# A change to a kernel

A Trainium2 kernel in raw Bass. Each change is traced through the code before it is run; then its result is given, and at the end why.

## The inputs

From the reference program:

~~~python
kernel_name = 'mk_flamingo_gated_d4_seqx_r8_7474b8'
~~~

The reference program's inputs, by name, type and shape:

~~~text
x: float32 [8, 256, 128]
ctx_1024: float32 [8, 256, 128]
g_xattn: float32 [4]
g_ffn: float32 [4]
L0_xattn_W_lin: float32 [256, 128]
L0_xattn_b_lin: float32 [128]
L0_xattn_W_gate: float32 [256, 128]
L0_xattn_b_gate: float32 [128]
L0_ffn_weight: float32 [128, 128]
L0_ffn_bias: float32 [128]
L0_ffn_lora_A: float32 [8, 8, 128]
L0_ffn_lora_B: float32 [8, 128, 8]
L0_ffn_gate_w: float32 [8, 128]
L0_ffn_gate_b: float32 [8]
L1_ffn_Wg: float32 [8, 128]
L1_ffn_W1: float32 [8, 128, 512]
L1_ffn_b1: float32 [8, 512]
L1_ffn_W2: float32 [8, 512, 128]
L1_ffn_b2: float32 [8, 128]
L2_xattn_ln_l_w: float32 [128]
L2_xattn_ln_l_b: float32 [128]
L2_xattn_ln_c_w: float32 [128]
L2_xattn_ln_c_b: float32 [128]
L2_xattn_Wq: float32 [128, 1024]
L2_xattn_Wkv: float32 [128, 2048]
L2_xattn_Wo: float32 [1024, 128]
L2_xattn_bo: float32 [128]
L2_ffn_w_gate: float32 [352, 128]
L2_ffn_w_up: float32 [352, 128]
L2_ffn_w_down: float32 [128, 352]
L3_xattn_Wq: float32 [128, 128]
L3_xattn_bq: float32 [128]
L3_xattn_Wk: float32 [128, 128]
L3_xattn_bk: float32 [128]
L3_xattn_Wv: float32 [128, 128]
L3_xattn_bv: float32 [128]
L3_ffn_router: float32 [128, 8]
L3_ffn_experts_gate: float32 [8, 128, 64]
L3_ffn_experts_up: float32 [8, 128, 64]
L3_ffn_experts_down: float32 [8, 64, 128]
L3_ffn_shared_gate: float32 [128, 128]
L3_ffn_shared_up: float32 [128, 128]
L3_ffn_shared_down: float32 [128, 128]
~~~

## The kernel

This version passes the check below. Parts that the changes do not touch are left out, as marked.

~~~python
import concourse.bass as bass
from concourse import mybir
from contextlib import ExitStack
def flamingo_gated_kernel(nc, A, out):
    from math import exp
    f32, f16, i32, u32 = mybir.dt.float32, mybir.dt.float16, mybir.dt.int32, mybir.dt.uint32
    ALU, ACT, AX = mybir.AluOpType, mybir.ActivationFunctionType, mybir.AxisListType
    P = D = 128
    B, T = A["x"].shape[0], A["x"].shape[1]
    QT = T // P
    TT = QT
    W = TT * P
    NC = B
    S = 3
    IT = (NC - 2) // S
    E = A["L1_ffn_W1"].shape[0]
    I1 = A["L1_ffn_W1"].shape[2]
    M1 = I1 // P
    R = A["L0_ffn_lora_A"].shape[1]
    HD = 64
    INNER = A["L2_xattn_Wq"].shape[1]
    H2 = INNER // HD
    NJ = H2 // 2
# ... lines 24 to 28 left out
    FB = 16
    ctx = ExitStack()
    with ctx:
        def sb(name, shape, dt):
            return ctx.enter_context(nc.sbuf_tensor(name, shape, dt))
        def sem(name):
            return ctx.enter_context(nc.semaphore(name))
# ... lines 36 to 42 left out
        Wh, Wl = sb("weights_hi", [P, cols], f16), sb("weights_lo", [P, cols], f16)
        def wh(name):
            return Wh[:, at[name][0]:at[name][0] + at[name][1]]
        def wl(name):
            return Wl[:, at[name][0]:at[name][0] + at[name][1]]
# ... lines 48 to 51 left out
        BIAS = sb("bias_rows", [P, bcols], f16)
        def bias(name, lo=0, n=None):
            o = bat[name][0] + lo
            return BIAS[:, o:o + (n or bat[name][1])]
        ONES = sb("ones", [P, P], f16)
        IDENT = sb("identity", [P, P], f32)
        IOTA = sb("iota", [P, E], f32)
        DECAY = sb("decay", [P, T], f32)
        EMAX, EMIN = exp(11.0), exp(-11.0)
        MHALF = sb("minus_half", [P, TT], f32)
        PHALF = sb("plus_half", [P, TT], f32)
        GATE = sb("tanh_gates", [P, 2, 4], f32)
        NV = 6 + E * M1
        VEC = sb("vector_columns", [P, NV], f32)
        XIN = [sb(f"x_in{s}", [P, W], f32) for s in range(S)]
        CTX = [sb(f"ctx{s}", [P, W], f32) for s in range(S)]
# ... lines 68 to 71 left out
        WTh = [sb(f"wT_hi{s}", [P, W], f16) for s in range(S)]
        WTl = [sb(f"wT_lo{s}", [P, W], f16) for s in range(S)]
# ... lines 74 to 79 left out
        STAT = [sb(f"stat{s}", [P, TT, 6], f32) for s in range(S)]
        MV = [sb(f"mean_var{s}", [P, TT, 2], f32) for s in range(S)]
        VE = [sb(f"var_eps{s}", [P, TT], f32) for s in range(S)]
        RSTD = [sb(f"rstd{s}", [P, TT], f32) for s in range(S)]
        LG = [sb(f"logits{s}", [P, TT, E], f32) for s in range(S)]
        MX = [sb(f"top{s}", [P, TT, 8], f32) for s in range(S)]
        IX = [sb(f"top_at{s}", [P, TT, 8], u32) for s in range(S)]
        OH = [sb(f"one_hot{s}", [P, 2, TT, E], f32) for s in range(S)]
        RS = [sb(f"router_small{s}", [P, 8, TT], f32) for s in range(S)]
        G = [sb(f"gates{s}", [P, TT, E], f32) for s in range(S)]
        SM = [sb(f"softmax_small{s}", [P, 8, TT], f32) for s in range(S)]
        QB = W // FB
        AREA_WORDS = cols
        AREA = sb("area", [P, AREA_WORDS], f32)
# ... lines 94 to 109 left out
        STAGE = AREA[:, 0:cols]
        NQ = 2 * K2 * D + I2
        LEAK, EXPA = (sb(n, [P, QT, T], f32)[:, :, :] for n in ("leaky", "exp0"))
        EAh, EAl = (sb(n, [P, QT, T], f16)[:, :, :] for n in ("exp0_hi", "exp0_lo"))
        U1 = E * M1 // 2
        NH = 6
        HF, Hh, Hl = area([NH, 2 * W], f32), area([NH, 2 * W], f16), area([NH, 2 * W], f16)
        top[0] = 0
        NK = 3
# ... lines 119 to 121 left out
        NE, NP = 3 * QT, 3 * QT
        EF = area([NE, 2 * T], f32)
        Ph, Pl = area([NP, 2 * T], f16), area([NP, 2 * T], f16)
        OF = area([2, TT, P], f32)
        OTh, OTl = area([NJ, W], f16), area([NJ, W], f16)
        RC = area([2, 2 * QT], f32)
# ... lines 128 to 131 left out
        FH, FM = area([TT, I2], f32), area([TT, I2], f32)
        FHTh, FHTl = area([K2, W], f16), area([K2, W], f16)
        FA, FS = area([TT, I2 // FB], f32), area([TT, I2 // FB], f32)
        top[0] = late
        AT, AF = area([TT, N3], f32), area([TT, N3], f32)
        A3h, A3l = area([K3, W], f16), area([K3, W], f16)
        BANK = [ctx.enter_context(nc.psum_tensor(f"bank{b}", [P, 512], f32)) for b in range(8)]
        FP4 = 10
        ROUTE_A, ROUTE_B = ("a", "a1", "a2", "a3"), ("b", "b1", "b2", "b3", "b4", "b5")
        def route(n):
            return [(n, k) for k in ROUTE_A + ROUTE_B]
        def ln(n, split=True):
            return [(n, "stat"), (n, "apply")] + [(n, "split")] * split
        EARLY = [("ctx", "a"), ("ctx", "b")] + ln("ln_c") + ln("ln_0a") + [
            ("att0", "score"), ("att0", "norm"), ("att0", "exp"), ("att0", "mix"), ("att0", "turn"), ("gates0", "a"), ("gates0", "b")] \
            + ln("ln_0f") + route("logit0") + [("lora0",), ("base0",)] + ln("ln_1a", False) + [("hadamard1",)] \
            + ln("ln_1f") + route("logit1")
        EXPERTS = [("h", 0), ("h", 1), ("h", 2)]
# ... lines 150 to 152 left out
        HEADS = ln("ln_2a", False) + ln("ln_2b")
        HEADS = [t for n, l in enumerate(HEADS) for t in ([l, ("v", n)] if n < 2 * TT else [l])] + [("kq", 0), ("kq", 1)]
# ... lines 155 to 157 left out
        LATE = ln("ln_2f", False) + [("quant2", k) for k in range(FP4)] + [("quant2", "turn")] + [("gateup2", n) for n in range(TT)] \
            + [("quanth", k) for k in range(FP4)] + [("hT", k) for k in range(K2)] + [("down2",)] + ln("ln_3a") + [
            ("k3",), ("q3",), ("v3",), ("att3", "score"), ("att3", "exp"), ("att3", "turn"), ("out3",)] + ln("ln_3f") + route("logit3") + [("ff3", n) for n in range(TT)] + [("aT", k) for k in range(K3)] + [("down3",)]
        SPLITS = {"ctxT", "ln_c", "ln_0a", "ln_0f", "ln_1f", "ln_2b", "ln_3a", "ln_3f", "wT", "lora0", "v", "kq", "oT",
# ... lines 162 to 185 left out
        def lows(step):
            n, k = step[0], step[-1]
            if n == "w":
                return [("kq", k + 2)] * (k + 2 < NJ) + [("oT", k - 5)] * (0 <= k - 5 < NJ)
            if step == ("gates0", "a"):
                return [("wT",)]
            if step == ("att0", "turn") or n == "kq" and k > 1:
                return []
            return [t for t in tiles(step) if t[0] in SPLITS]
        class Count:
            def __init__(self, per_iteration=0, more=0):
                self.per_iteration, self.more = per_iteration, more
            def __mul__(self, n):
                return Count(self.per_iteration * n, self.more * n)
            def __add__(self, n):
                return Count(self.per_iteration, self.more + n)
        class Registers:
            def __init__(self, eng, i, stood=None):
                self.eng, self.i, self.base, self.used, self.stood = eng, i, {}, 0, stood
                self.ring = [eng.alloc_register(name=f"count{k}") for k in range(16)]
            def __call__(self, n):
                if n.per_iteration not in self.base:
                    r = self.base[n.per_iteration] = self.eng.alloc_register(name=f"base{n.per_iteration}")
                    self.eng.reg_mul(r, self.i, n.per_iteration)
                r = self.ring[self.used % 16]
                self.used += 1
                self.eng.reg_add(r, self.base[n.per_iteration], n.more)
                return r
        number = {}
        def no(eng, n):
            return n if isinstance(n, int) else number[eng](n)
        def stand(eng):
            if eng in number:
                eng.sem_inc(number[eng].stood, 1)
        SHARE = 1.0
        ENGINES = ("tensor", "scalar", "vector", "gpsimd")
# ... lines 222 to 234 left out
        def alike(steps):
            return {e: list(steps) for e in ENGINES}
        def merge(heavy, *chains):
            room = [0]
            for name, _ in heavy:
                room.append(room[-1] + (SHARE if name[0] in ("h", "o") else 1))
            out = {}
            starts = []
            for chain in chains:
                at_, t = [], 0
                for name, c in chain:
                    at_.append(t)
                    t += timing(name)[4]
                starts.append([next(n for n in range(len(heavy)) if room[n + 1] * t > x * room[-1]) for x in at_])
            for n, e in enumerate(ENGINES):
                placed = []
                for m, (chain, start) in enumerate(zip(chains, starts)):
                    latest = 0
                    for k, (step, x) in enumerate(zip(chain, start)):
                        latest = min(len(heavy) - 1, max(latest, x + timing(step[0])[n]))
                        turn = placed[-1][1] + 1 if placed and placed[-1][0] == latest and placed[-1][2] == m else 0
                        placed.append((latest, turn, m, step))
                placed.sort(key=lambda v: v[:3])
                out[e] = []
                for x, h in enumerate(heavy):
                    out[e] += [h] + [v[3] for v in placed if v[0] == x]
            return out
        def then(*orders):
            return {e: [step for o in orders for step in o[e]] for e in ENGINES}
        def steps(names, c):
            return [(n, c) for n in names]
        def slot(c, late=True, early=True):
            return merge(steps(EXPERTS + HEADS, c), *[steps(LATE, c - 1)] * late, *[steps(EARLY, c + 1)] * early)
        HEAVY = {"h", "o", "v", "kq", "s", "av", "oT", "proj2", "ln_2b", "set", "vec"}
        HB = 5
        class Part:
# ... lines 271 to 279 left out
                def number_of(kind, t, s):
                    self.total[kind] += 1
                    self.order[kind, t, s] = self.total[kind]
# ... lines 283 to 299 left out
            def count(self, n0, n, k):
                return Count(n, n0 + k) if self.looped else n0 + k
            def tile_no(self, t, s):
                b, k = self.slot[t, s]
                return self.count(self.n0[b], self.n[b], k)
            def high_no(self, t, s):
                return self.count(self.first["high"], self.total["high"], self.order["high", t, s])
            def low_no(self, t, s):
                return self.count(self.first["low"], self.total["low"], self.order["low", t, s])
            def norm_no(self, name, s):
                return self.count(self.first["norm"], self.total["norm"], self.order["norm", name, s])
            def apply_no(self, name, s):
                return self.count(self.first["apply"], self.total["apply"], self.order["apply", name, s])
            def done_no(self):
                return self.count(self.first["part"], 1, 0)
        ROW_W = ["L0g", "L0b", "lora", "L1g"]
        QUANT_W = ["gate2", "up2", "down2"]
        GROUPS = [("L0x",), ("L1a", "L1b"), ("L2q", "L2kv", "L2o"), ("L3q", "L3k", "L3v", "L3r", "L3gate", "L3up", "L3d")]
        PIECES = []
        for g, names in enumerate(GROUPS):
            a, z = at[names[0]][0], at[names[-1]][0] + at[names[-1]][1]
            while a < z:
                n = min(1024, z - a)
                PIECES.append((g, a, n))
                a += n
        pieces = lambda *gs: [("piece", k) for k, p in enumerate(PIECES) if p[0] in gs]
        opening = [("set", n) for n in ROW_W] + [("vec", 0)] + pieces(0)
        start = then(alike(steps(opening, 0)), merge(steps(EARLY, 0), steps(pieces(1), 0)),
                     merge(steps(EXPERTS, 0), steps(EARLY, 1), steps(pieces(2), 0)),
                     merge(steps(HEADS, 0), steps(pieces(3) + [("fp4", k) for k in range(FP4)] + [("set", n) for n in QUANT_W], 0)))
        first = Part(start)
# ... lines 331 to 333 left out
            def __init__(self, part, c):
                self.s, self.n = c % S, Count(S, c) if part.looped else c
        def run(eng, e, step, stood=None):
            for name, c in first.steps[e]:
                step(first, name, Chunk(first, c))
            with eng.Fori(0, IT) as i:
                number[eng] = Registers(eng, i, stood)
                for name, c in main.steps[e]:
                    step(main, name, Chunk(main, c))
            del number[eng]
            for name, c in last.steps[e]:
                step(last, name, Chunk(last, c))
        group_loaded = [sem(f"weights_loaded{g}") for g in range(len(GROUPS))]
        rows_loaded = sem("rows_loaded")
        x_loaded, ctx_loaded, stored = ([sem(f"{n}{s}") for s in range(S)] for n in ("x_loaded", "ctx_loaded", "x_stored"))
        filled = [sem(f"bank_filled{b}") for b in range(8)]
        split_hi = sem("split_high_ready")
        split_lo = sem("split_low_ready")
        EV = {n: sem(n) for n in (
# ... lines 353 to 355 left out
            "exp0", "exp0_high", "exp0_split", "weighted", "gate_tanhs", "diff0", "diff1", "diff3", "two0", "two1", "two3",
            "lora_scaled", "moe_input", "h_ready", "h_high", "h_low", "p_exp", "p_clipped", "p_high", "p_low", "heads_out",
            "x_quant", "tanh2", "h2_quant", "score_max", "p3_ready", "tanh3", "act3", "pads",
            "rec_copied", "expert_added", "base0_used", "proj2_used", "down2_used", "out3_used", "g2_used", "u2_used", "g3_used",
            "u3_used", "logit1_used", "logit3_used")}
        part_done = sem("part_done")
        pool_stood, pe_stood, dve_stood = sem("pool_stood"), sem("tensor_stood"), sem("vector_stood")
        pool_setup = sem("pool_setup")
        dve_step = sem("vector_step")
        def nth(c, n=1, k=0):
            return c.n * n + (k + 1)
        def nth2(c):
            return Count(16, 16 * (c.n.more // S) + 16) if isinstance(c.n, Count) else 16 * (c.n // S) + 16
        def until_filled(eng, p, t, c):
            b = p.slot[t, c.s][0]
            eng.wait_ge(filled[b], no(eng, p.tile_no(t, c.s)))
            return BANK[b]
        def used(p, t, c):
            n, k = t[0], t[1] if len(t) > 1 else 0
            if n in SPLITS:
                return split_lo, p.low_no(t, c.s)
            if n in ("h", "s", "av", "o"):
                of = {"h": U1, "s": NJ * QT, "av": NJ, "o": E}[n]
                return EV[{"h": "h_ready", "s": "p_exp", "av": "heads_out", "o": "expert_added"}[n]], \
                    nth(c, of, k * QT + t[2] if n == "s" else k)
            if n in ("g2", "u2", "g3", "u3", "sh3"):
                return EV[{"sh3": "act3"}.get(n, n + "_used")], nth(c, TT, k)
            return EV[{"vec": "vec_ready", "recT": "rec_copied", "score0": "leaky_ready", "mix0": "weighted", "gates0": "gate_tanhs",
                       "logit0": "lora_scaled", "s3": "p3_ready", "down3": "x_final"}.get(n, n + "_used")], nth(c)
        def until_drained(eng, p, t, c):
            before = p.before[t, c.s]
            if before:
                signal, n = used(p, before[0], Chunk(p, before[1]))
                eng.wait_ge(signal, no(eng, n))
            elif p is not first:
                eng.wait_ge(part_done, no(eng, p.done_no()))
            return BANK[p.slot[t, c.s][0]]
        def bank(p, t, c):
            return BANK[p.slot[t, c.s][0]]
# ... lines 395 to 399 left out
        def st(name, a=0, n=None):
            o = at[name][0] + a
            return STAGE[:, o:o + (n if n is not None else at[name][1])]
        ROWS_WORDS = 4 * D + D + bcols + NQ + 2 * (NQ // FB)
        ROW_AREA = sb("row_area", [P, ROWS_WORDS], f32)
        wcol = [0]
        def work(rows, n):
            wcol[0] += n
            assert wcol[0] <= ROWS_WORDS
            return ROW_AREA[0:rows, wcol[0] - n:wcol[0]]
        ROWS = work(P, 4 * D)
        VROW = work(NV, D)
        BROW = work(1, bcols)
        QROWS = work(P, NQ)
        QMAX, QSCALE = work(P, NQ // FB), work(P, NQ // FB)
        QMAG = AREA[:, at["L2d"][0] + at["L2d"][1] - NQ:at["L2d"][0] + at["L2d"][1]]
        weight_loads = [[] for _ in GROUPS]
        def wload(dst, src):
            weight_loads[wload.group].append((dst, src))
# ... lines 419 to 443 left out
        row_loads = [
            (ROWS[0:E * R, 0:D], A["L0_ffn_lora_A"].rearrange("e r d -> (e r) d")),
            (ROWS[E * R:E * R + E, 0:D], A["L0_ffn_gate_w"]),
            (ROWS[:, D:2 * D], A["L0_ffn_weight"]),
            (ROWS[:, 2 * D:2 * D + E * R].rearrange("p (e r) -> p e r", e=E), A["L0_ffn_lora_B"].rearrange("e o r -> o e r")),
            (ROWS[0:E, 3 * D:4 * D], A["L1_ffn_Wg"])]
# ... lines 450 to 452 left out
        def brow(name, a, n):
            return BROW[0:1, bat[name][0] + a:bat[name][0] + a + n]
# ... lines 455 to 468 left out
        def _(sp):
            def load(c, s):
                sp.wait_ge(EV["x_in_read"], c + 1)
                sp.dma_start(tok(XIN[s]), x_v[:, bass.ds(c * TT, TT), :]).then_inc(x_loaded[s], 16)
                sp.wait_ge(EV["ctx_read"], c + 1)
                sp.dma_start(tok(CTX[s]), c_v[:, bass.ds(c * TT, TT), :]).then_inc(ctx_loaded[s], 16)
            def store(c, s):
                sp.wait_ge(EV["x_final"], c + 1)
                sp.dma_start(o_v[:, bass.ds(c * TT, TT), :], tok(X[s])).then_inc(stored[s], 16)
# ... lines 478 to 480 left out
            for dst, src in row_loads:
                sp.dma_start(dst, src).then_inc(rows_loaded, 16)
            for g, group in enumerate(weight_loads):
                for dst, src in group:
# ... lines 485 to 492 left out
            for s in range(S):
                sp.wait_ge(stored[s], 16 * (1 + len(range(s, NC, S))))
        DPARTS = [(slice(0, P), slice(0, full * D)), (slice(0, I2 - full * P), slice(full * D, K2 * D))]
        ER = E * R
        CS = N3 - 512
# ... lines 498 to 500 left out
        def _(pool):
            zeros = EV["zeros"]
            nc.gpsimd.memset(QROWS[:, 0:2 * K2 * D], 0.0).then_inc(zeros, 1)
            nc.gpsimd.memset(BROW[:, :], 0.0).then_inc(zeros, 1)
            nc.gpsimd.memset(IDENT[:, :], 0.0).then_inc(pool_setup, 1)
            pool.wait_ge(pool_setup, 1)
            nc.gpsimd.affine_select(out=IDENT[:, :], in_=IDENT[:, :], compare_op=ALU.not_equal, fill=1.0, base=0,
                                    pattern=[[-1, P]], channel_multiplier=1)
# ... lines 509 to 516 left out
            i.then_inc(EV["constants"], 1)
            nc.gpsimd.memset(BIAS[:, :], 0.0).then_inc(zeros, 1)
            nc.gpsimd.memset(V1h[:, :, :, HD:HD + 1], 1.0).then_inc(EV["pads"], 1)
            for n, (g, q) in enumerate((g, q) for g in range(2) for q in (QMh, QMl)):
                pool.wait_ge(EV["pads"], n + 1)
                nc.gpsimd.memset(q[(1 - g) * HD:(2 - g) * HD, :, g * T:(g + 1) * T], 0.0).then_inc(EV["pads"], 1)
            def step(p, name, c):
                s, n, k = c.s, name[0], name[-1]
                if n.startswith("ln_") and k == "stat":
                    pool.wait_ge(EV["var_ready"], no(pool, p.norm_no(n, s)))
                    nc.gpsimd.tensor_tensor(RSTD[s][:, :], VE[s][:, :], MHALF[:, :], ALU.pow).then_inc(EV["rstd_ready"], 1)
                if name == ("att0", "norm"):
                    pool.wait_ge(EV["norm_var"], no(pool, nth(c)))
                    nc.gpsimd.tensor_tensor(SM[s][:, 1, :], SM[s][:, 0, :], PHALF[:, :], ALU.pow).then_inc(EV["norm_root"], 1)
                if n == "h":
                    pool.wait_ge(EV["h_ready"], no(pool, nth(c, U1, k)))
                    stand(pool)
                    nc.gpsimd.tensor_scalar(Hh[:, k % NH, :], HF[:, k % NH, :], 1.0, 0.0, ALU.mult, ALU.add)\
                        .then_inc(EV["h_high"], 1)
                    pool.wait_ge(EV["h_high"], no(pool, nth(c, U1, k)))
                    stand(pool)
                    nc.gpsimd.tensor_tensor(Hl[:, k % NH, :], HF[:, k % NH, :], Hh[:, k % NH, :], ALU.subtract)\
                        .then_inc(EV["h_low"], 1)
                if n == "w" and k < NJ:
                    for u in range(k * QT, (k + 1) * QT):
                        pool.wait_ge(EV["p_clipped"], no(pool, nth(c, NJ * QT, u)))
                        stand(pool)
                        nc.gpsimd.tensor_scalar(Ph[:, u % NP, :], EF[:, u % NE, :], 1.0, 0.0, ALU.mult, ALU.add)\
                            .then_inc(EV["p_high"], 1)
                        pool.wait_ge(EV["p_high"], no(pool, nth(c, NJ * QT, u)))
                        stand(pool)
                        nc.gpsimd.tensor_tensor(Pl[:, u % NP, :], EF[:, u % NE, :], Ph[:, u % NP, :], ALU.subtract)\
                            .then_inc(EV["p_low"], 1)
            run(pool, "gpsimd", step, pool_stood)
        @block.scalar
        def _(act):
            def high(p, t, c, dst, rows=slice(0, P), scale=1.0, src=None, last=True, bias=None):
                b = until_filled(act, p, t, c)
                i = nc.scalar.activation(dst, b[rows, 0:W] if src is None else src(b), ACT.Copy if bias is None else ACT.Identity,
                                         scale=scale, **({} if bias is None else {"bias": bias}))
                if last:
                    i.then_inc(split_hi, 1)
            act.wait_ge(rows_loaded, 16 * len(row_loads))
            nc.scalar.activation(GATE[:, :, :], GATE[:, :, :], ACT.Tanh).then_inc(EV["gate_tanh"], 1)
            act.wait_ge(EV["zeros"], 3)
            nc.scalar.copy(BIAS[0:1, :], BROW[0:1, :]).then_inc(EV["bias_high"], 1)
            def step(p, name, c):
                s, n, k = c.s, name[0], name[-1]
                if n == "set":
# ... lines 566 to 576 left out
                if n == "vec":
                    b = until_filled(act, p, name, c)
                    nc.scalar.copy(VEC[:, :], b[:, 0:NV]).then_inc(EV["vec_ready"], 1)
                    act.wait_ge(EV["vec_ready"], 1)
                if n == "piece":
                    g, a, w = PIECES[k]
                    act.wait_ge(group_loaded[g], 16 * len(weight_loads[g]))
                    nc.scalar.copy(Wh[:, a:a + w], STAGE[:, a:a + w]).then_inc(EV["piece_high"], 1)
                if name == ("ctx", "a"):
                    act.wait_ge(EV["constants"], 1)
                    act.wait_ge(ctx_loaded[s], no(act, nth2(c)))
                    nc.scalar.copy(C1h[s][:, :, 0:D], t3(CTX[s])).then_inc(EV["ctx_high"], 1)
                    b = until_filled(act, p, ("ctxT",), c)
                    nc.scalar.activation(TMP[s][:, :], b[:, 0:W], ACT.Square).then_inc(EV["kv_ready"], 1)
                    high(p, ("ctxT",), c, CTh[s][:, :])
                if name == ("ctx", "b"):
                    b = until_filled(act, p, ("recT",), c)
                    nc.scalar.copy(RTOK[s][:, :], b[:, 0:W]).then_inc(EV["rec_copied"], 1)
                if n in ("ln_0a", "ln_0f", "ln_1f", "ln_3a", "ln_3f") and k == "split":
                    high(p, (n,), c, QTh[s][:, :])
# ... lines 597 to 606 left out
                if name == ("att0", "norm"):
                    act.wait_ge(EV["leaky_ready"], no(act, nth(c)))
                    for j in range(QT):
                        i = nc.scalar.activation(EXPA[:, j, :], LEAK[:, j, :], ACT.Square, accum_out=SM[s][:, 2, j:j + 1])
                    i.then_inc(EV["square_ready"], 1)
                if name == ("att0", "exp"):
                    act.wait_ge(EV["norm_scale"], no(act, nth(c)))
                    for j in range(QT):
                        i = nc.scalar.activation(EXPA[:, j, :], LEAK[:, j, :], ACT.Exp, scale=SM[s][:, 3, j:j + 1])
                    i.then_inc(EV["exp0"], 1)
                    act.wait_ge(EV["exp0"], no(act, nth(c)))
                    nc.scalar.copy(EAh, EXPA).then_inc(EV["exp0_high"], 1)
                if name == ("att0", "turn"):
                    high(p, ("wT",), c, WTh[s][:, :])
                if name == ("gates0", "a"):
                    ps = until_filled(act, p, ("gates0",), c)[:, :].rearrange("p (t c d) -> p t c d", t=TT, c=2)
                    nc.scalar.activation(t3(TMP[s]), ps[:, :, 0, :], ACT.Tanh)
                    nc.scalar.activation(t3(TMP2[s]), ps[:, :, 1, :], ACT.Tanh, scale=0.5).then_inc(EV["gate_tanhs"], 1)
                if n.startswith("logit") and k == "a3":
                    act.wait_ge(EV["diff" + n[-1]], no(act, nth(c)))
                    if n == "logit3":
                        nc.scalar.activation(G[s][:, :, :], LG[s][:, :, :], ACT.Exp)
# ... lines 629 to 631 left out
                if n == "h":
                    act.wait_ge(EV["h_low"], no(act, nth(c, U1, k)))
                    b = until_filled(act, p, ("h", k), c)
                    for i in range(2):
                        m = 2 * k + i
                        z = nc.scalar.activation(HF[:, k % NH, i * W:(i + 1) * W], b[:, i * W:(i + 1) * W], ACT.Gelu,
                                                 bias=VEC[:, 6 + m:7 + m], scale=1.0)
                    z.then_inc(EV["h_ready"], 1)
                if n == "v":
                    h = k % 2
                    high(p, name, c, V1h[:, k // 2, h * H2 // 2:(h + 1) * H2 // 2, 0:HD],
                         src=lambda b: b[:, :].rearrange("p (h d) -> p h d", d=HD))
# ... lines 644 to 649 left out
                if n == "s":
                    for i in range(QT):
                        u = k * QT + i
                        act.wait_ge(EV["p_low"], no(act, nth(c, NJ * QT, u)))
                        ps = until_filled(act, p, ("s", k, i), c)
                        nc.scalar.activation(EF[:, u % NE, :], ps[:, :], ACT.Exp).then_inc(EV["p_exp"], 1)
                if n == "w":
                    if 0 <= k - 4 < NJ:
                        high(p, ("oT", k - 4), c, OTh[:, k - 4, :])
                if name == ("quant2", "turn"):
                    high(p, ("quant2",), c, QTh[s][:, :])
                if n == "gateup2":
                    b = until_filled(act, p, ("g2", k), c)
                    nc.scalar.activation(FM[:, k, :], b[:, 0:I2], ACT.Tanh, scale=0.5).then_inc(EV["tanh2"], 1)
                if n == "hT":
                    r = slice(0, min(P, I2 - k * P))
# ... lines 666 to 670 left out
                if name == ("att3", "exp"):
                    act.wait_ge(EV["score_max"], no(act, nth(c)))
                    ps = bank(p, ("s3",), c)
                    for j in range(QT):
# ... lines 675 to 679 left out
                if n == "ff3":
                    b = until_filled(act, p, ("g3", k), c)
                    nc.scalar.activation(AT[:, k, 0:512], b[:, :], ACT.Tanh, scale=0.5).then_inc(EV["tanh3"], 1)
                    b = until_filled(act, p, ("sh3", k), c)
                    nc.scalar.activation(AT[:, k, 512:N3], b[:, 0:CS], ACT.Tanh, scale=0.5).then_inc(EV["tanh3"], 1)
                if n == "aT":
                    high(p, name, c, A3h[:, k, :])
            run(act, "scalar", step)
        @block.vector
        def _(dve):
            V = nc.vector
            count, made = [0], [None]
            def mark(ins, sm=None, value=None):
                if sm is None:
                    count[0] += 1
                    sm, value = dve_step, count[0]
                ins.then_inc(sm, 1)
                made[0] = (sm, value)
            def settle():
                dve.wait_ge(made[0][0], no(dve, made[0][1]))
            def low(p, t, c, dst, hi, src=None, scale=None, done=True, add=None):
                dve.wait_ge(split_hi, no(dve, p.high_no(t, c.s)))
                b = bank(p, t, c)
                v = b[:, 0:W] if src is None else src(b)
                if scale is not None:
                    i = V.scalar_tensor_tensor(dst, v, scale, hi, ALU.mult, ALU.subtract)
                elif add is not None:
                    i = V.scalar_tensor_tensor(dst, v, add, hi, ALU.add, ALU.subtract)
                else:
                    i = V.tensor_tensor(dst, v, hi, ALU.subtract)
                if done:
                    mark(i, split_lo, p.low_no(t, c.s))
            def fp4(src, n, big, amax, scale):
                v = src.rearrange("p (n f) -> p n f", f=FB)
                m = big.rearrange("p (n f) -> p n f", f=FB)
                wide = lambda t: t.unsqueeze(2).broadcast_to([P, n // FB, FB])
                return [lambda: V.tensor_reduce(amax, v, axis=AX.X, op=ALU.max, apply_absolute_value=True),
                        lambda: V.tensor_scalar(scale, amax, 1.0 / 6.0, 1e-12, ALU.mult, ALU.max),
                        lambda: V.reciprocal(amax, scale),
                        lambda: V.tensor_scalar(amax, amax, 1.0 - 2.0 ** -23, None, ALU.mult),
                        lambda: V.tensor_tensor(v, v, wide(amax), ALU.mult),
                        lambda: V.tensor_scalar(big.bitcast(i32), src.bitcast(i32), 0x7F800000, None, ALU.bitwise_and),
                        lambda: V.tensor_scalar(big, big, 1.0, 1.5 * 2.0 ** 22, ALU.max, ALU.mult),
                        lambda: V.tensor_tensor(src, src, big, ALU.add),
                        lambda: V.tensor_tensor(src, src, big, ALU.subtract),
                        lambda: V.tensor_tensor(v, v, wide(scale), ALU.mult)]
# ... lines 726 to 728 left out
            for s in range(S):
                dve.sem_inc(stored[s], 16)
            mark(V.memset(DECAY[:, :], 0.9)); settle()
            dve.wait_ge(EV["bias_high"], 1)
            mark(V.tensor_tensor(BIAS[32:33, :], BROW[0:1, :], BIAS[0:1, :], ALU.subtract)); settle()
            dve.sem_inc(EV["h_low"], NH)
            dve.wait_ge(rows_loaded, 16 * len(row_loads))
            dve.wait_ge(EV["constants"], 1)
            done = {}
            def keep(key):
                done[key] = made[0]
            def need(*keys):
                for v in dict.fromkeys(done[key] for key in keys if key in done):
                    dve.wait_ge(v[0], no(dve, v[1]))
            def route(p, c, n, k, off, stride, factor, full):
                s, t = c.s, (n,)
                need(("route", s))
                if k == "a":
                    b = until_filled(dve, p, t, c)
                    lg = b[:, 0:TT * stride].rearrange("p (t c) -> p t c", c=stride)[:, :, off:off + E]
                    i = V.tensor_copy(LG[s][:, :, :], lg)
                    mark(i) if n == "logit0" else mark(i, EV[n + "_used"], nth(c))
                if k == "a1":
                    stand(dve)
                    for j in range(TT):
                        i = V.max(MX[s][:, j, :], LG[s][:, j, :])
                    mark(i)
                if k == "a2":
                    for j in range(TT):
                        i = V.max_index(IX[s][:, j, :], MX[s][:, j, :], LG[s][:, j, :])
                    mark(i)
                if k == "a3":
                    if full:
                        mark(V.tensor_tensor(LG[s][:, :, :], LG[s][:, :, :], MX[s][:, :, 0:1].broadcast_to([P, TT, E]), ALU.subtract))
                    mark(V.tensor_tensor(RS[s][:, 0, :], MX[s][:, :, 1], MX[s][:, :, 0], ALU.subtract),
                         EV["diff" + n[-1]], nth(c))
                    mark(V.tensor_tensor(OH[s][:, :, :, :], IOTA[:, :].unsqueeze(1).unsqueeze(1).broadcast_to([P, 2, TT, E]),
                                         IX[s][:, :, 0:2].rearrange("p t j -> p j t").unsqueeze(3).broadcast_to([P, 2, TT, E]),
                                         ALU.is_equal))
                if k == "b":
                    dve.wait_ge(EV["two" + n[-1]], no(dve, nth(c)))
                    if full:
                        mark(V.tensor_reduce(RS[s][:, 2, :], G[s][:, :, :], axis=AX.X, op=ALU.add))
                    else:
                        mark(V.tensor_scalar(RS[s][:, 2, :], RS[s][:, 1, :], 1.0, None, ALU.add))
                if k == "b1":
                    mark(V.reciprocal(RS[s][:, 3, :], RS[s][:, 2, :]))
                if k == "b2":
                    mark(V.tensor_scalar(RS[s][:, 3, :], RS[s][:, 3, :], factor, None, ALU.mult))
                if k == "b3":
                    mark(V.tensor_tensor(RS[s][:, 4, :], RS[s][:, 3, :], RS[s][:, 1, :], ALU.mult))
                if k == "b4":
                    mark(V.tensor_tensor(OH[s][:, :, :, :], OH[s][:, :, :, :],
                                         RS[s][:, 3:5, :].unsqueeze(3).broadcast_to([P, 2, TT, E]), ALU.mult))
                if k == "b5":
                    i = V.tensor_tensor(G[s][:, :, :], OH[s][:, 0, :, :], OH[s][:, 1, :, :], ALU.add)
                    mark(i, EV["moe_input"], nth(c)) if n == "logit1" else mark(i)
                keep(("route", s))
            def add_bank(p, t, c, gate):
                need(("X", c.s))
                b, s = until_filled(dve, p, t, c), c.s
                mark(V.scalar_tensor_tensor(X[s][:, :], b[:, 0:W], gate, X[s][:, :], ALU.mult, ALU.add), *used(p, t, c))
                keep(("X", s))
            gx = lambda l: GATE[:, 0, l:l + 1]
            gf = lambda l: GATE[:, 1, l:l + 1]
            def step(p, name, c):
# ... lines 795 to 811 left out
                if n == "vec":
                    dve.wait_ge(EV["vec_ready"], 1)
                    dve.wait_ge(EV["gate_tanh"], 1)
                if n == "piece":
                    g, a, w = PIECES[k]
                    dve.wait_ge(EV["piece_high"], k + 1)
                    mark(V.tensor_tensor(Wl[:, a:a + w], STAGE[:, a:a + w], Wh[:, a:a + w], ALU.subtract), EV["piece_low"], k + 1)
                if n == "fp4":
                    need("rows")
                    i = fp4(QROWS, NQ, QMAG, QMAX, QSCALE)[k]()
# ... lines 822 to 829 left out
                    low(p, ("ctxT",), c, CTl[s][:, :], CTh[s][:, :])
                if n.startswith("ln_"):
                    src, dst = {"ln_c": (CTX[s], TMP[s]), "ln_0a": (XIN[s], Q[s]), "ln_2b": (Q[s], Q[s])}.get(n, (X[s], Q[s]))
                    if k == "stat":
                        need(*{"ln_c": [], "ln_0a": [], "ln_2b": [("Q", s)]}.get(n, [("X", s)]))
                        if n == "ln_0a":
                            dve.wait_ge(x_loaded[s], no(dve, nth2(c)))
# ... lines 837 to 841 left out
                        mark(i); settle()
                        mark(V.tensor_scalar(VE[s][:, :], MV[s][:, :, 1], 1e-5, None, ALU.add), EV["var_ready"], p.norm_no(n, s))
                    if k == "apply":
                        if n == "ln_c":
                            until_filled(dve, p, ("recT",), c)
                        dve.wait_ge(EV["rstd_ready"], no(dve, p.norm_no(n, s)))
                        if n != "ln_c":
                            need(("Q", s))
# ... lines 850 to 882 left out
                    for j in range(TT):
                        i = V.tensor_scalar(TMP[s][:, j * D:(j + 1) * D], v[:, j, 0:D], SM[s][:, 5, j:j + 1], None, ALU.mult)
                    mark(i, EV["weighted"], nth(c))
                if name == ("gates0", "a"):
                    low(p, ("wT",), c, WTl[s][:, :], WTh[s][:, :])
                if name == ("gates0", "b"):
                    dve.wait_ge(EV["gate_tanhs"], no(dve, nth(c)))
                    need(("Q", s))
# ... lines 891 to 935 left out
                def low_kq(j):
                    low(p, ("kq", j), c, KTl[:, j % NK, :], KTh[:, j % NK, :], done=False)
                    for g in range(2):
                        r = slice(g * HD, (g + 1) * HD)
                        low(p, ("kq", j), c, QMl[r, j % NK, g * T:(g + 1) * T], QMh[r, j % NK, g * T:(g + 1) * T],
                            scale=HD ** -0.5, done=g == 1, src=lambda b: b[r, W:2 * W])
# ... lines 942 to 1031 left out
            def begin_iteration():
                dve.sem_clear(dve_step)
                count[0] = 0
                done.clear()
# ... lines 1036 to 1051 left out
        def _(pe):
            mm = nc.tensor.matmul
            def product(o, ah, al, bh, bl, start=True, stop=True):
                mm(o, ah, bh, start=start, stop=False)
                mm(o, al, bh, start=False, stop=False)
                return mm(o, ah, bl, start=False, stop=stop)
            def fill(i, p, t, c):
                i.then_inc(filled[p.slot[t, c.s][0]], 1)
            def transposes(p, t, c, src, rows=P, n=TT):
                b = until_drained(pe, p, t, c)
                if rows < P:
                    stand(pe)
                for j in range(n):
                    i = nc.tensor.transpose(b[0:rows, j * P:(j + 1) * P], src(j), IDENT[:, :])
                fill(i, p, t, c)
            def turn(p, t, c, parts):
                b = until_drained(pe, p, t, c)
                for o, src, rows in parts:
                    i = nc.tensor.transpose(b[0:src.shape[1], o:o + rows], src, IDENT[0:rows, 0:rows])
                fill(i, p, t, c)
            pe.wait_ge(EV["constants"], 1)
            pe.wait_ge(rows_loaded, 16 * len(row_loads))
            def step(p, name, c):
                s, n, k = c.s, name[0], name[-1]
                if n == "set":
                    if k in QUANT_W:
                        pe.wait_ge(EV["rows_quant"], 1)
                    q = lambda i, j: QROWS[0:min(P, I2 - j * P), (i * K2 + j) * D:(i * K2 + j + 1) * D]
                    tall = lambda i: [(j * P, q(i, j), min(P, I2 - j * P)) for j in range(K2)]
# ... lines 1081 to 1096 left out
                if name == ("att0", "score"):
                    pe.wait_ge(split_lo, no(pe, p.low_no(("ln_0a",), s)))
                    ps = until_drained(pe, p, ("score0",), c)
                    for j in range(QT):
# ... lines 1101 to 1111 left out
                    pe.wait_ge(EV["weighted"], no(pe, nth(c)))
                    transposes(p, ("wT",), c, lambda j: col(TMP[s], j))
                if name == ("gates0", "a"):
                    if not p.looped and p is first:
                        pe.wait_ge(EV["piece_low"], len(pieces(0)))
                    pe.wait_ge(split_lo, no(pe, p.low_no(("wT",), s)))
                    w = lambda t, j: t[:, j * 2 * D:(j + 1) * 2 * D]
                    ps = until_drained(pe, p, ("gates0",), c)
                    for j in range(TT):
# ... lines 1121 to 1125 left out
                if n in ("logit0", "logit1", "logit3") and k == "a":
                    pe.wait_ge(split_lo, no(pe, p.low_no(({"logit0": "ln_0f", "logit1": "ln_1f", "logit3": "ln_3f"}[n],), s)))
                    ps = until_drained(pe, p, (n,), c)
                    w = {"logit0": "L0g", "logit1": "L1g", "logit3": "L3r"}[n]
# ... lines 1130 to 1139 left out
                if n == "base0":
                    pe.wait_ge(split_lo, no(pe, p.low_no(("lora0",), s)))
                    ps = until_drained(pe, p, name, c)
                    for j in range(TT):
# ... lines 1144 to 1149 left out
                if n == "h":
                    if k == 0:
                        pe.wait_ge(EV["moe_input"], no(pe, nth(c)))
                        if p is first:
                            pe.wait_ge(EV["piece_low"], len(pieces(0, 1)))
                    ps = until_drained(pe, p, name, c)
                    for j in range(2):
# ... lines 1157 to 1159 left out
                if n == "o" and k < E:
                    pe.wait_ge(EV["h_low"], no(pe, nth(c, U1, k * M1 // 2 + M1 // 2 - 1) + NH))
                    ps = until_drained(pe, p, name, c)
                    for j in range(TT):
# ... lines 1164 to 1291 left out
_INS = ['x', 'ctx_1024', 'g_xattn', 'g_ffn', 'L0_xattn_W_lin', 'L0_xattn_b_lin', 'L0_xattn_W_gate', 'L0_xattn_b_gate',
# ... lines 1293 to 1298 left out
def kernel(**inputs):
# ... lines 1300 to 1305 left out
    for name in _INS:
        a = _np.ascontiguousarray(inputs[name])
        arrays[f"in_{name}_dram"] = a
        args[name] = nc.dram_tensor(f"in_{name}_dram", a.shape, _mybir.dt.from_np(a.dtype), kind="ExternalInput").ap()
    out = nc.dram_tensor("out_0_dram", arrays["in_x_dram"].shape, _mybir.dt.float32, kind="ExternalOutput").ap()
# ... lines 1311 to 1314 left out
~~~

## The check

Each version is built for the chip and then run in the instruction-level simulator with its race detector on. The run must end, and the outputs must be finite and agree with the reference within bounds. A version can fail by a data race, a semaphore race, a deadlock, NaN or inf, wrong values, a read of memory that it has not written, or a refusal by the build. The simulator fills memory that was never written with NaN and refuses most reads of bytes that still belong to an earlier tile.

## Change 1, to the kernel above

~~~diff
--- before.py
+++ after.py
@@ -142,8 +142,9 @@
             return [(n, k) for k in ROUTE_A + ROUTE_B]
         def ln(n, split=True):
             return [(n, "stat"), (n, "apply")] + [(n, "split")] * split
-        EARLY = [("ctx", "a"), ("ctx", "b")] + ln("ln_c") + ln("ln_0a") + [
-            ("att0", "score"), ("att0", "norm"), ("att0", "exp"), ("att0", "mix"), ("att0", "turn"), ("gates0", "a"), ("gates0", "b")] \
+        EARLY = [("ctx", "a"), ("ctx", "b")] + ln("ln_0a") + [
+            ("att0", "score"), ("att0", "norm"), ("att0", "exp"), ("att0", "mix"), ("att0", "turn")] + ln("ln_c") + [
+            ("gates0", "a"), ("gates0", "b")] \
             + ln("ln_0f") + route("logit0") + [("lora0",), ("base0",)] + ln("ln_1a", False) + [("hadamard1",)] \
             + ln("ln_1f") + route("logit1")
         EXPERTS = [("h", 0), ("h", 1), ("h", 2)]
@@ -187,7 +188,7 @@
             n, k = step[0], step[-1]
             if n == "w":
                 return [("kq", k + 2)] * (k + 2 < NJ) + [("oT", k - 5)] * (0 <= k - 5 < NJ)
-            if step == ("gates0", "a"):
+            if step == ("ln_c", "stat"):
                 return [("wT",)]
             if step == ("att0", "turn") or n == "kq" and k > 1:
                 return []
@@ -319,12 +320,13 @@
         for g, names in enumerate(GROUPS):
             a, z = at[names[0]][0], at[names[-1]][0] + at[names[-1]][1]
             while a < z:
-                n = min(1024, z - a)
+                n = min(512, z - a)
                 PIECES.append((g, a, n))
                 a += n
         pieces = lambda *gs: [("piece", k) for k, p in enumerate(PIECES) if p[0] in gs]
         opening = [("set", n) for n in ROW_W] + [("vec", 0)] + pieces(0)
-        start = then(alike(steps(opening, 0)), merge(steps(EARLY, 0), steps(pieces(1), 0)),
+        n = EARLY.index(("ln_c", "stat"))
+        start = then(alike(steps(EARLY[:n] + opening, 0)), merge(steps(EARLY[n:], 0), steps(pieces(1), 0)),
                      merge(steps(EXPERTS, 0), steps(EARLY, 1), steps(pieces(2), 0)),
                      merge(steps(HEADS, 0), steps(pieces(3) + [("fp4", k) for k in range(FP4)] + [("set", n) for n in QUANT_W], 0)))
         first = Part(start)
@@ -356,7 +358,7 @@
             "exp0", "exp0_high", "exp0_split", "weighted", "gate_tanhs", "diff0", "diff1", "diff3", "two0", "two1", "two3",
             "lora_scaled", "moe_input", "h_ready", "h_high", "h_low", "p_exp", "p_clipped", "p_high", "p_low", "heads_out",
             "x_quant", "tanh2", "h2_quant", "score_max", "p3_ready", "tanh3", "act3", "pads",
-            "rec_copied", "expert_added", "base0_used", "proj2_used", "down2_used", "out3_used", "g2_used", "u2_used", "g3_used",
+            "bias_ready", "rec_copied", "expert_added", "base0_used", "proj2_used", "down2_used", "out3_used", "g2_used", "u2_used", "g3_used",
             "u3_used", "logit1_used", "logit3_used")}
         part_done = sem("part_done")
         pool_stood, pe_stood, dve_stood = sem("pool_stood"), sem("tensor_stood"), sem("vector_stood")
@@ -522,6 +524,11 @@
                 nc.gpsimd.memset(q[(1 - g) * HD:(2 - g) * HD, :, g * T:(g + 1) * T], 0.0).then_inc(EV["pads"], 1)
             def step(p, name, c):
                 s, n, k = c.s, name[0], name[-1]
+                if n == "piece":
+                    g, a, w = PIECES[k]
+                    pool.wait_ge(EV["piece_high"], k + 1)
+                    nc.gpsimd.tensor_tensor(Wl[:, a:a + w], STAGE[:, a:a + w], Wh[:, a:a + w], ALU.subtract)\
+                        .then_inc(EV["piece_low"], 1)
                 if n.startswith("ln_") and k == "stat":
                     pool.wait_ge(EV["var_ready"], no(pool, p.norm_no(n, s)))
                     nc.gpsimd.tensor_tensor(RSTD[s][:, :], VE[s][:, :], MHALF[:, :], ALU.pow).then_inc(EV["rstd_ready"], 1)
@@ -529,20 +536,12 @@
                     pool.wait_ge(EV["norm_var"], no(pool, nth(c)))
                     nc.gpsimd.tensor_tensor(SM[s][:, 1, :], SM[s][:, 0, :], PHALF[:, :], ALU.pow).then_inc(EV["norm_root"], 1)
                 if n == "h":
-                    pool.wait_ge(EV["h_ready"], no(pool, nth(c, U1, k)))
-                    stand(pool)
-                    nc.gpsimd.tensor_scalar(Hh[:, k % NH, :], HF[:, k % NH, :], 1.0, 0.0, ALU.mult, ALU.add)\
-                        .then_inc(EV["h_high"], 1)
                     pool.wait_ge(EV["h_high"], no(pool, nth(c, U1, k)))
                     stand(pool)
                     nc.gpsimd.tensor_tensor(Hl[:, k % NH, :], HF[:, k % NH, :], Hh[:, k % NH, :], ALU.subtract)\
                         .then_inc(EV["h_low"], 1)
                 if n == "w" and k < NJ:
                     for u in range(k * QT, (k + 1) * QT):
-                        pool.wait_ge(EV["p_clipped"], no(pool, nth(c, NJ * QT, u)))
-                        stand(pool)
-                        nc.gpsimd.tensor_scalar(Ph[:, u % NP, :], EF[:, u % NE, :], 1.0, 0.0, ALU.mult, ALU.add)\
-                            .then_inc(EV["p_high"], 1)
                         pool.wait_ge(EV["p_high"], no(pool, nth(c, NJ * QT, u)))
                         stand(pool)
                         nc.gpsimd.tensor_tensor(Pl[:, u % NP, :], EF[:, u % NE, :], Ph[:, u % NP, :], ALU.subtract)\
@@ -556,10 +555,6 @@
                                          scale=scale, **({} if bias is None else {"bias": bias}))
                 if last:
                     i.then_inc(split_hi, 1)
-            act.wait_ge(rows_loaded, 16 * len(row_loads))
-            nc.scalar.activation(GATE[:, :, :], GATE[:, :, :], ACT.Tanh).then_inc(EV["gate_tanh"], 1)
-            act.wait_ge(EV["zeros"], 3)
-            nc.scalar.copy(BIAS[0:1, :], BROW[0:1, :]).then_inc(EV["bias_high"], 1)
             def step(p, name, c):
                 s, n, k = c.s, name[0], name[-1]
                 if n == "set":
@@ -577,6 +572,9 @@
                 if n == "vec":
                     b = until_filled(act, p, name, c)
                     nc.scalar.copy(VEC[:, :], b[:, 0:NV]).then_inc(EV["vec_ready"], 1)
+                    nc.scalar.activation(GATE[:, :, :], GATE[:, :, :], ACT.Tanh).then_inc(EV["gate_tanh"], 1)
+                    act.wait_ge(EV["zeros"], 3)
+                    nc.scalar.copy(BIAS[0:1, :], BROW[0:1, :]).then_inc(EV["bias_high"], 1)
                     act.wait_ge(EV["vec_ready"], 1)
                 if n == "piece":
                     g, a, w = PIECES[k]
@@ -637,6 +635,8 @@
                         z = nc.scalar.activation(HF[:, k % NH, i * W:(i + 1) * W], b[:, i * W:(i + 1) * W], ACT.Gelu,
                                                  bias=VEC[:, 6 + m:7 + m], scale=1.0)
                     z.then_inc(EV["h_ready"], 1)
+                    act.wait_ge(EV["h_ready"], no(act, nth(c, U1, k)))
+                    nc.scalar.copy(Hh[:, k % NH, :], HF[:, k % NH, :]).then_inc(EV["h_high"], 1)
                 if n == "v":
                     h = k % 2
                     high(p, name, c, V1h[:, k // 2, h * H2 // 2:(h + 1) * H2 // 2, 0:HD],
@@ -654,6 +654,10 @@
                         ps = until_filled(act, p, ("s", k, i), c)
                         nc.scalar.activation(EF[:, u % NE, :], ps[:, :], ACT.Exp).then_inc(EV["p_exp"], 1)
                 if n == "w":
+                    if k < NJ:
+                        for u in range(k * QT, (k + 1) * QT):
+                            act.wait_ge(EV["p_clipped"], no(act, nth(c, NJ * QT, u)))
+                            nc.scalar.copy(Ph[:, u % NP, :], EF[:, u % NE, :]).then_inc(EV["p_high"], 1)
                     if 0 <= k - 4 < NJ:
                         high(p, ("oT", k - 4), c, OTh[:, k - 4, :])
                 if name == ("quant2", "turn"):
@@ -729,10 +733,7 @@
             for s in range(S):
                 dve.sem_inc(stored[s], 16)
             mark(V.memset(DECAY[:, :], 0.9)); settle()
-            dve.wait_ge(EV["bias_high"], 1)
-            mark(V.tensor_tensor(BIAS[32:33, :], BROW[0:1, :], BIAS[0:1, :], ALU.subtract)); settle()
             dve.sem_inc(EV["h_low"], NH)
-            dve.wait_ge(rows_loaded, 16 * len(row_loads))
             dve.wait_ge(EV["constants"], 1)
             done = {}
             def keep(key):
@@ -812,10 +813,8 @@
                 if n == "vec":
                     dve.wait_ge(EV["vec_ready"], 1)
                     dve.wait_ge(EV["gate_tanh"], 1)
-                if n == "piece":
-                    g, a, w = PIECES[k]
-                    dve.wait_ge(EV["piece_high"], k + 1)
-                    mark(V.tensor_tensor(Wl[:, a:a + w], STAGE[:, a:a + w], Wh[:, a:a + w], ALU.subtract), EV["piece_low"], k + 1)
+                    dve.wait_ge(EV["bias_high"], 1)
+                    mark(V.tensor_tensor(BIAS[32:33, :], BROW[0:1, :], BIAS[0:1, :], ALU.subtract), EV["bias_ready"], 1); settle()
                 if n == "fp4":
                     need("rows")
                     i = fp4(QROWS, NQ, QMAG, QMAX, QSCALE)[k]()
@@ -830,6 +829,8 @@
                     low(p, ("ctxT",), c, CTl[s][:, :], CTh[s][:, :])
                 if n.startswith("ln_"):
                     src, dst = {"ln_c": (CTX[s], TMP[s]), "ln_0a": (XIN[s], Q[s]), "ln_2b": (Q[s], Q[s])}.get(n, (X[s], Q[s]))
+                    if name == ("ln_c", "stat"):
+                        low(p, ("wT",), c, WTl[s][:, :], WTh[s][:, :])
                     if k == "stat":
                         need(*{"ln_c": [], "ln_0a": [], "ln_2b": [("Q", s)]}.get(n, [("X", s)]))
                         if n == "ln_0a":
@@ -842,8 +843,8 @@
                         mark(i); settle()
                         mark(V.tensor_scalar(VE[s][:, :], MV[s][:, :, 1], 1e-5, None, ALU.add), EV["var_ready"], p.norm_no(n, s))
                     if k == "apply":
-                        if n == "ln_c":
-                            until_filled(dve, p, ("recT",), c)
+                        if n in ("ln_c", "ln_0a"):
+                            until_filled(dve, p, ("wT",) if n == "ln_c" else ("recT",), c)
                         dve.wait_ge(EV["rstd_ready"], no(dve, p.norm_no(n, s)))
                         if n != "ln_c":
                             need(("Q", s))
@@ -883,8 +884,6 @@
                     for j in range(TT):
                         i = V.tensor_scalar(TMP[s][:, j * D:(j + 1) * D], v[:, j, 0:D], SM[s][:, 5, j:j + 1], None, ALU.mult)
                     mark(i, EV["weighted"], nth(c))
-                if name == ("gates0", "a"):
-                    low(p, ("wT",), c, WTl[s][:, :], WTh[s][:, :])
                 if name == ("gates0", "b"):
                     dve.wait_ge(EV["gate_tanhs"], no(dve, nth(c)))
                     need(("Q", s))
@@ -1070,10 +1069,10 @@
                     i = nc.tensor.transpose(b[0:src.shape[1], o:o + rows], src, IDENT[0:rows, 0:rows])
                 fill(i, p, t, c)
             pe.wait_ge(EV["constants"], 1)
-            pe.wait_ge(rows_loaded, 16 * len(row_loads))
             def step(p, name, c):
                 s, n, k = c.s, name[0], name[-1]
                 if n == "set":
+                    pe.wait_ge(rows_loaded, 16 * len(row_loads))
                     if k in QUANT_W:
                         pe.wait_ge(EV["rows_quant"], 1)
                     q = lambda i, j: QROWS[0:min(P, I2 - j * P), (i * K2 + j) * D:(i * K2 + j + 1) * D]
@@ -1112,9 +1111,10 @@
                     pe.wait_ge(EV["weighted"], no(pe, nth(c)))
                     transposes(p, ("wT",), c, lambda j: col(TMP[s], j))
                 if name == ("gates0", "a"):
-                    if not p.looped and p is first:
+                    if p is first:
                         pe.wait_ge(EV["piece_low"], len(pieces(0)))
-                    pe.wait_ge(split_lo, no(pe, p.low_no(("wT",), s)))
+                        pe.wait_ge(EV["bias_ready"], 1)
+                    pe.wait_ge(split_lo, no(pe, p.low_no(("ln_c",), s)))
                     w = lambda t, j: t[:, j * 2 * D:(j + 1) * 2 * D]
                     ps = until_drained(pe, p, ("gates0",), c)
                     for j in range(TT):
~~~

### Trace

1. The hunks in order.
- `EARLY`: `ln_c` moves behind `("att0","turn")`.
- `lows`: the low half of `wT` is counted at `("ln_c","stat")`.
- `PIECES`: 512 columns instead of 1024.
- `start`: `EARLY[:n]` of chunk 0 runs before `opening`.
- One new semaphore, `bias_ready`.
- Pool: gains the piece subtraction (`Wl`, `STAGE`, `Wh`) and loses the `Hh` and `Ph` casts.
- ScalarE: `rows_loaded` goes, `GATE` and `BIAS` move into `vec`, and the `Hh` and `Ph` casts arrive.
- VectorE: start-up waits and the bias subtraction move, pieces go, the `wT` low moves, and `ln_c`/`ln_0a` apply wait on `wT`/`recT`.
- TensorE: `rows_loaded` moves into `set`, and `gates0` waits on `bias_ready` and the `ln_c` low.

2. Does `GATE` or `BROW` get read before its DMA lands? TensorE waits `rows_loaded, 16 * len(row_loads)` in every `set`, four of which precede `("vec",0)`. ScalarE runs tanh after `until_filled(act, p, name, c)` for `vec`, so the full count is behind it. `zeros` reaches 3 only after the `QROWS`, `BROW` and `BIAS` memsets. Closed by those two waits.

3. VectorE lost its own `rows_loaded` wait. Its printed row reads come later: `BROW` after `bias_high >= 1`, `QROWS` in `fp4` after `vec_ready`. Both signals are raised by ScalarE behind the filled `vec` bank. `DECAY` is its own memset, and `constants` is still awaited. The VectorE `set` lines are left out.

4. `BIAS[32:33]`: both inputs start at partition 0, so no cross-quadrant pair of SBUF inputs arises. The result raises `bias_ready` to 1. `gates0` in `first` waits for 1. Does any step in `EARLY[:n]` use biases, gates or weights? The printed parts of `ctx`, `ln_0a` and `att0` read `CTX`, `XIN`, `CTh`, `LEAK` and `EXPA`. The first weight product printed is `gates0`, guarded by `piece_low`.

5. `TMP[s]` has changed its sequence: square, weighted, normalised context, tanh. The `ln_0a` apply write into `Q[s]` must follow TensorE's `recT` read. The old guard was in `ln_c` apply. The new line `until_filled(dve, p, ("wT",) if n == "ln_c" else ("recT",), c)` puts the `recT` wait in `ln_0a` apply, which precedes `mix`. `ln_c` apply then overwrites `TMP` after `wT` is filled, so the transposes that read the weighted values are complete. ScalarE's tanh into `TMP` waits for `gates0` filled, and TensorE computes that after the `ln_c` low. Each overwrite has its wait.

6. `Q[s]` in `ln_0a` apply: the `recT` fill of chunk c also stands behind TensorE's work on chunk c-3, which finished a slot earlier. `CTX[s]` is overwritten only after `ctx_read`, whose increment is left out. `RSTD` and `VE` are numbered by `norm_no`, drawn from the new order, and both norms still alternate stat and apply.

7. Numbers of highs and lows. VectorE now issues the `wT` low in `("ln_c","stat")` and the `ln_c` low in `("ln_c","split")`, matching `lows`. `gates0` waits for the `ln_c` number, which is larger than the `wT` one on the same single-engine semaphore. Hence `WTl` is complete too.

8. In `start` the `wT` bank keeps its data through `opening`, since the low comes after it. Could a `set` tile take that bank and wait for a drain VectorE has not reached? `HEAVY` contains `set` and `vec` and not `wT`; `HB = 5` separates banks, although the allocator is left out. TensorE's next light tile is `ln_c`, issued after VectorE's stat step becomes reachable. No cycle is visible.

9. Pieces on Pool. ScalarE raises `piece_high` once per piece in order; Pool waits `k + 1`, subtracts fp32 minus fp16 into fp16 in SBUF (as `Hl` does) and raises `piece_low` once. Smaller pieces alter `len(pieces(0, 1))` consistently, since all printed counts use `len`. One engine remains the only incrementer of each.

10. Area reuse after pieces leave VectorE. `HF` is written behind a filled `h` bank, and TensorE waits `piece_low` for groups 0 and 1 before `h` 0. `QMAG` ends with `L2d`, which is in no group, but its `NQ` columns might reach back into a neighbouring staged group. Does VectorE then write under Pool's read? `ln_2a`/`ln_2b` in `HEADS` make VectorE wait `rstd_ready` from Pool, and Pool's group 2 pieces stand earlier in its order. Pool's in-order queue alone is not a barrier between its eight cores, as the Trainium skill's GPSIMD reference says of consecutive Pool instructions; however, completion of a waited instruction needs all eight cores, each of which has finished its earlier share. For `QMAG`, group 3 would matter only if laid out directly before the quantised weights; that layout is left out.

11. Casting on ScalarE. For `h` 0: `h_low` is seeded with `NH = 6`, so 1 passes; two Gelu halves write slot 0, `h_ready` becomes 1, ScalarE waits for 1, then copies to `Hh`. Pool subtracts at `h_high >= 1`, giving `h_low = 7`. For `h` 6, slot 0 again: the wait for 7 covers Pool's reads of `HF` and `Hh`. TensorE's earlier reads of `Hh` are behind the filled bank, the same chain the Pool cast used. Later `h` steps of the same chunk repeat this modulo 6.

12. `Ph`: ScalarE waits `p_clipped` before copying. `s` waits `p_low` for `NE = 3 * QT` slots back, now depending on ScalarE's own `w` of k-3. That is a cycle only if `w` k-3 stood behind `s` k; `w` prepares `kq` k+2 for a later `s`, which suggests `s` k before `w` k. The list itself is left out.

13. `stand` was dropped with the Pool casts and is not called on ScalarE, whose `Registers` has no `stood`. The ring of 16 registers serves wait counts consumed in sequence. One extra semaphore is small against the 256 on the core, of which some are reserved.

14. Weighing: no printed line yields a certain fault. The riskiest new access is the `TMP` overwrite in `ln_c` apply, closed by the wait on `wT`. Remaining doubts are the hidden `timing` skews, which could give a deadlock, and the `QMAG` neighbourhood, which could give a race. The forecast is a pass.

Verdict before the run: it passes the check (chance of passing: 72 in 100).

### Result

The version passed the check.

## Why change 1 passed

A near version failed with a data race:

~~~text
RaceCondition: Single-core race (core 0)
WRITE(temp2_0) without proper synchronization with prior op READ(temp2_0) which is DVE instruction #36, but this WRITE is only synchronized with DVE instructions through #35.
Prior Instruction I-3324 : DVE TensorTensor wait:S[split_high_ready]>=8 out=[dt.float16@normed_ctxT_lo0_set:[[256, 128], [1, 256]]] in=[dt.float32@temp2_0_set:[[256, 128], [1, 256]], dt.float16@normed_ctxT_hi0_set:[[256, 128], [1, 256]]] op=AluOpType.subtract  update:S[split_low_ready]++1
[cut]
~~~

From that version to this one:

~~~diff
--- before.py
+++ after.py
@@ -1115,5 +1115,5 @@
                         pe.wait_ge(EV["piece_low"], len(pieces(0)))
                         pe.wait_ge(EV["bias_ready"], 1)
-                    pe.wait_ge(split_lo, no(pe, p.low_no(("wT",), s)))
+                    pe.wait_ge(split_lo, no(pe, p.low_no(("ln_c",), s)))
                     w = lambda t, j: t[:, j * 2 * D:(j + 1) * 2 * D]
                     ps = until_drained(pe, p, ("gates0",), c)
~~~

The tightest place is the reuse of `TMP2[s]` (`temp2_0` for s = 0). ScalarE overwrites it in `("gates0", "a")` with `nc.scalar.activation(t3(TMP2[s]), ps[:, :, 1, :], ACT.Tanh, scale=0.5)`, behind the filled `gates0` bank. The message shows that VectorE's low half of `ln_c` reads the same buffer: output `normed_ctxT_lo0`, input `temp2_0`.

The passing kernel ran `ln_c` before `wT`, so the `wT` number on `split_lo` covered both subtractions. The change puts the `wT` low in `("ln_c", "stat")`, ahead of the `ln_c` low. A wait on the `wT` number can then pass while the `ln_c` low is still reading `TMP2`.

The near version had that wait. Its message reports a write of `temp2_0` unordered with this read. The writer is not named; likely it is the tanh above.

This version waits on `p.low_no(("ln_c",), s)`. The chain is: `ln_c` low completes, TensorE computes `gates0`, the bank is filled, ScalarE writes. `split_lo` is raised in VectorE's order, so the later number also covers `WTl`. The deciding rule comes from the code and the message: a counting wait covers no increment past its number, so where an overwrite hangs on that wait alone, the number must reach the last reader in the new order, or a later step of that engine.

The trace in hindsight. The forecast was right. Step 7 decided it: `gates0` waits for the `ln_c` number, which is larger than the `wT` one. Step 5 used the same wait, but only for `TMP`. It never named `TMP2`, the buffer the near version raced on, and step 14 called the `wT` wait before the `TMP` overwrite the riskiest place. 

Steps 8, 10 and 12 rested partly on left-out lines: bank allocation, the area layout and the order of `s` and `w`. The result settles those doubts for the simulator, which met neither a deadlock nor a race there. It settles nothing about the chip.

To carry over. When steps that share one counting semaphore swap order, check that each wait names the number of the last step it must cover, and list every scratch buffer, here `TMP2`, whose overwrite hangs on that wait.
